# A change to a kernel

A Trainium2 kernel in raw Bass. Each change is traced through the code before it is run; then its result is given, and at the end why.

## The inputs

The reference program's inputs, by name, type and shape:

~~~text
x: float32 [64, 32, 512]
cond_128: float32 [64, 128]
fside_S_0: float32 [32]
L0_cond_W0: float32 [128, 128]
L0_cond_b0: float32 [128]
L0_cond_W1: float32 [128, 128]
L0_cond_b1: float32 [128]
L0_cond_W2: float32 [128, 8]
L0_cond_b2: float32 [8]
L0_cond_weight: float32 [8, 32, 32, 1]
L0_cond_bias_k: float32 [8, 32]
L0_attn_in_proj_w: float32 [10304, 512]
L0_attn_conv_weight: float32 [6144, 4]
L0_attn_conv_bias: float32 [6144]
L0_attn_dt_bias: float32 [64]
L0_attn_A_log: float32 [64]
L0_attn_D: float32 [64]
L0_attn_norm_weight: float32 [4096]
L0_attn_out_proj_w: float32 [512, 4096]
L0_cond2_weight: float32 [32, 8, 9]
L0_cond2_c_weight: float32 [32, 128]
L0_ffn_weight: float32 [512, 512]
L0_ffn_bias: float32 [512]
L0_ffn_centroids: float32 [64, 512]
L0_ffn_assignments: int32 [512]
~~~

## The kernel

This version passes the check below. Parts that the changes do not touch are left out, as marked.

~~~python
from contextlib import ExitStack
import concourse.bass as bass
from concourse import mybir
from concourse.alu_op_type import AluOpType as ALU
F32 = mybir.dt.float32
FR = mybir.dt.float32r
I32 = mybir.dt.int32
ACT = mybir.ActivationFunctionType
AX = mybir.AxisListType
NT = 16
NS = 32
XP = 520
RW = 3
RO = 2
C_ID, C_U, C_GM, C_WM, C_ONE, C_R, C_V, C_B4, C_T16, C_IOTA, C_END = 0, 128, 256, 384, 512, 640, 768, 800, 804, 820, 821
P_CW, P_CB, P_D, P_NW, P_B0, P_B1, P_DTB, P_AL, P_FS, P_END = 0, 192, 240, 272, 304, 305, 306, 307, 308, 309
ATANH = (0.3333333366025886, 0.19999853166420317, 0.14296178984803795, 0.10853288028800023, 0.11612164156967222)
GELU_IN = 128 + 128 + 64 + 8
class Queue:
    def __init__(self, book, step=1):
        self.items, self.book = [], book
    def wait(self, kind, key):
        self.items.append(("wait", kind, key))
    def op(self, fn, kind=None, key=None, step=1):
        if kind is not None:
            events = self.book.setdefault(kind, {})
            assert key not in events, (kind, key)
            events[key] = (len(events) + 1) * step
        self.items.append(("op", fn, kind, step))
    def emit(self, eng, sems):
        seen = {}
        for it in self.items:
            if it[0] == "wait":
                v = self.book[it[1]][it[2]]
                if seen.get(it[1], 0) < v:
                    eng.wait_ge(sems[it[1]], v)
                    seen[it[1]] = v
            else:
                ins = it[1](eng)
                if it[2] is not None:
                    ins.then_inc(sems[it[2]], it[3])
def adaln_attn_ffn_kernel(nc, x, emb, gin, b2, wbank, biask, w_in, w_dt, w_out, prm, cst, cw4, ctxw,
                          w_ffn, b_ffn, asg, x2s, out):
    ctx = ExitStack()
    with ctx:
        def sb(name, shape, dt=F32):
            return ctx.enter_context(nc.sbuf_tensor(name, shape, dt))
# ... lines 48 to 68 left out
        pb = sb("pb", [128, 576])
        xb = sb("xb", [64, 448], FR)
        cb = sb("cb", [128, 2, 512])
        big = sb("big", [128, 9216])
        xs = big[:, 0:2048].rearrange("p (j t) -> p j t", j=4)
        gate = big[:, 2048:4096].rearrange("p (j t) -> p j t", j=4)
        xsd = big[:, 4096:6144].rearrange("p (j t) -> p j t", j=4)
        Mb = big[:, 6144:7168].rearrange("p (b h q t) -> p b h q t", b=2, h=8, q=2)
        Bs = big[:, 8192:8704]
        Cs = big[:, 8704:9216]
        dtx = sb("dtx", [128, 2, 512])
        Lt = sb("Lt", [128, 1024])
        gmt = sb("gmt", [128, 2, 64])
        csel = sb("csel", [64, 128])[:, :]
        y = sb("y", [128, 2, 512])
        yq = sb("yq", [128, 512])
        yg = sb("yg", [128, 512])
        ysum = sb("ysum", [128, 256])
        yss = sb("yss", [128, 2, 128])
        vr = sb("vr", [128, 4])
        rs = sb("rs", [128, 4])
        mh = sb("mh", [128, 2])
        C = sb("C", [128, C_END])
        P = sb("P", [128, P_END])
        AW = sb("AW", [128, NT, 32])
# ... lines 94 to 103 left out
        PS = ctx.enter_context(nc.psum_tensor("PS", [128, 8, 512], F32))
        PP, PT, PG, PY, PO = (0, 1, 4), 2, 3, (5, 6), (7, 7, 5, 6)
        SEG = (7, 6)
# ... lines 107 to 111 left out
        abl2 = xb[:, 192:448].rearrange("p (b t) -> p b t", b=2)
        def bc(a, *shape):
            return a.to_broadcast(list(shape))
        sp.op(lambda e: e.dma_start(gin_t, gin), "ld_g", 0, 16)
# ... lines 116 to 133 left out
        def load_w(u, m):
            q = 10 * u + m
            if q >= RW:
                qq = q - RW
                sp.wait("w_lo", (qq // 10, qq % 10))
                sp.wait("w_hi", (qq // 10, qq % 10))
            sp.op(lambda e: e.dma_start(rw[:, q % RW, :], w_in[(10 * (u % 8) + m)]), f"ld_w{q % RW}", (u, m), 16)
        def load_o(u, j):
            q = 4 * u + j
            if q >= RO:
                qq = q - RO
                sp.wait("o_lo", (qq // 4, qq % 4))
                sp.wait("o_hi", (qq // 4, qq % 4))
            sp.op(lambda e: e.dma_start(ro[:, q % RO, :], w_out[4 * (u % 8) + j]), f"ld_o{q % RO}", (u, j), 16)
        def split_w_hi(u, m):
            q = 10 * u + m
            act.wait(f"ld_w{q % RW}", (u, m))
            if u >= 1:
                act.wait("proj", (2 * u - 1, m))
            act.op(lambda e: e.copy(wh[:, m, :], rw[:, q % RW, :]), "w_hi", (u, m))
        def split_w_lo(u, m):
            q = 10 * u + m
            pool.wait("w_hi", (u, m))
            pool.op(lambda e: e.tensor_tensor(wl[:, m, :], rw[:, q % RW, :], f(wh[:, m, :]), ALU.subtract), "w_lo", (u, m))
        def split_o_hi(u, j):
            q, c = 4 * u + j, P_NW + 4 * (u % 8) + j
            act.wait(f"ld_o{q % RO}", (u, j))
            if u >= 1:
                act.wait("O", (2 * u - 1, 3))
            act.op(lambda e: e.mul(oh[:, j, :], ro[:, q % RO, :], P[:, c:c + 1]), "o_hi", (u, j))
        def split_o_lo(u, j):
            q, c = 4 * u + j, P_NW + 4 * (u % 8) + j
            dve.wait("o_hi", (u, j))
            dve.op(lambda e: e.scalar_tensor_tensor(out=ol[:, j, :], in0=ro[:, q % RO, :], scalar=P[:, c:c + 1],
                                                    in1=f(oh[:, j, :]), op0=ALU.mult, op1=ALU.subtract), "o_lo", (u, j))
# ... lines 169 to 172 left out
        def keep_busy(times):
            pe.wait("ones", 0)
            for _ in range(times):
                pe.op(lambda e: e.matmul(PS[:, PP[0], :], yh[:, 0, 0:128], yh[:, 0, :], start=True, stop=True))
# ... lines 177 to 224 left out
        dve.op(lambda e: e.tensor_copy(big[:, 4096:4224], PS[:, PY[0], 0:128]), "mx", 0)
        dve.wait("mix", 1)
        dve.op(lambda e: e.tensor_copy(attT, PS[0:8, PY[1], 0:64]), "mx", 1)
        keep_busy(1)
        pe.wait("mx", 1)
        pe.op(lambda e: e.matmul(PS[0:64, PG, 64:96], attT, bkt, start=True, stop=True), "mix", 2)
        def mixing_weights_pool(c):
            pool.wait("mx", 0)
            pool.wait("ld_wb", 0)
            tmp = big[:, 1024 * c:1024 * c + 1024].rearrange("p (t o k) -> p t o k", t=4, o=32)
            pool.op(lambda e: e.tensor_tensor(
                tmp, bc(attr[:, 4 * c:4 * c + 4, :].rearrange("p t (o k) -> p t o k", o=1), 128, 4, 32, 8),
                bc(wb.rearrange("p (u o) k -> p u o k", u=1), 128, 4, 32, 8), ALU.mult), "mxp", (c, 8))
            for k in (4, 2, 1):
                dst = tmp[:, :, :, 0:k] if k > 1 else AW[:, 4 * c:4 * c + 4, :].rearrange("p t (o k) -> p t o k", k=1)
                pool.wait("mxp", (c, 2 * k))
                pool.op(lambda e, k=k, dst=dst: e.tensor_tensor(dst, tmp[:, :, :, 0:k], tmp[:, :, :, k:2 * k], ALU.add),
                        "mxp", (c, k))
        def mixing_weights_part(T, c):
            n = c - T
            attp = PS[:, PY[0], 0:128].rearrange("p (t k) -> p t k", t=16)
            tmp = big[:, 256 * T:256 * c].rearrange("p (t o k) -> p t o k", t=n, o=32)
            dve.op(lambda e: e.tensor_tensor(
                tmp, bc(attp[:, T:c, :].rearrange("p t (o k) -> p t o k", o=1), 128, n, 32, 8),
                bc(wb.rearrange("p (u o) k -> p u o k", u=1), 128, n, 32, 8), ALU.mult), "mxt", T)
            dve.wait("mxt", T)
            dve.op(lambda e: e.tensor_reduce(AW[:, T:c, :], tmp, AX.X, ALU.add), "awt", T)
        def bias_split():
            dve.wait("mix", 2)
            dve.op(lambda e: e.tensor_copy(agbh, PS[0:64, PG, 64:96]), "mx", 2)
            dve.wait("mx", 2)
            dve.op(lambda e: e.tensor_tensor(agbl, PS[0:64, PG, 64:96], f(agbh), ALU.subtract), "mx", 3)
        def context_pe():
            pe.wait("ld_cx", 0)
            pe.wait("mx", 0)
            pe.op(lambda e: e.matmul(PS[:, PG, 128:192], yq[:, 0:128], eT, start=True, stop=True), "cx", 0)
        def side_inputs():
            dve.wait("ld_c4", 0)
            dve.op(lambda e: e.tensor_tensor(w4[:, :, :].rearrange("p q o -> p (q o)"), y[:, 1, 0:96], C[:, C_WM:C_WM + 96],
                                             ALU.mult), "w4", 0)
            cxt = yq[:, 128:192].rearrange("p (t b) -> p t b", b=4)
            dve.wait("cx", 0)
            dve.op(lambda e: e.tensor_tensor(cxt, PS[:, PG, 128:192].rearrange("p (t b) -> p t b", b=4),
                                             bc(C[:, C_B4:C_B4 + 4].rearrange("p (o b) -> p o b", o=1), 128, 16, 4), ALU.mult),
                   "cxm", 0)
            dve.wait("cxm", 0)
            dve.op(lambda e: e.tensor_reduce(yq[:, 192:208], cxt, AX.X, ALU.add), "cxm", 1)
            dve.wait("cxm", 1)
            dve.op(lambda e: e.tensor_scalar(cxb[:, :], yq[:, 192:208], P[:, P_FS:P_FS + 1], None, ALU.add), "cxm", 2)
        def dt_weights():
            act.wait("ld_wd", 0)
            act.op(lambda e: e.copy(wdh[:, :], cb[:, 0, 0:256]), "wd", 0)
            dve.wait("wd", 0)
            dve.op(lambda e: e.tensor_tensor(wdl[:, :], cb[:, 0, 0:256], f(wdh[:, :]), ALU.subtract), "wdl", 0)
        def decay_rates():
            dve.wait("ld_p", 0)
            dve.op(lambda e: e.tensor_scalar(s4[:, 0:1], P[:, P_AL:P_AL + 1], 80.0, None, ALU.min), "al", 0)
            act.wait("al", 0)
            act.op(lambda e: e.activation(s4[:, 1:2], s4[:, 0:1], ACT.Exp), "rate", 0)
            dve.wait("rate", 0)
            dve.op(lambda e: e.tensor_scalar(scol[:, :], s4[:, 1:2], -1.0, None, ALU.mult), "al", 1)
        def X_bank(T):
            return (PT, PO[0], PY[1], PP[2], PY[0], PO[0], PY[1], PY[0])[T] if T < 8 else PT
        def X_dve(T):
# ... lines 289 to 292 left out
            dve.op(lambda e: e.tensor_tensor(
                bd.rearrange("p (b o) -> p b o", b=4), bc(AW[:, T:T + 1, :], 128, 4, 32),
                bc(C[:, C_B4:C_B4 + 4].rearrange("p (b o) -> p b o", o=1), 128, 4, 32), ALU.mult), "bd", T)
            dve.wait("mx", 3)
            for b, src, kind in ((abh2, agbh, "ab"), (abl2, agbl, "abl")):
                dve.op(lambda e, b=b, src=src: e.tensor_tensor(
# ... lines 299 to 317 left out
        def X_split(T, dst_h=None):
            a = 128 * (T % 8)
            src = PS[:, X_bank(T), :].rearrange("p (k t) -> p k t", k=4)
            act.wait("X", T)
            act.op(lambda e: e.copy(xh[:, :, a:a + 128], src), "xh", T)
            dve.wait("xh", T)
            dve.op(lambda e: e.tensor_tensor(xl[:, :, a:a + 128], src, f(xh[:, :, a:a + 128]), ALU.subtract), "xl", T)
        def D_bank(b):
            return PT
# ... lines 327 to 340 left out
        def D_chain(b):
            d, x = pb[:, 0:256], pb[:, 256:512]
            bias = P[0:64, P_DTB:P_DTB + 1]
            count = [0]
            def step(fn):
                if count[0]:
                    dve.wait("dch", (b, count[0] - 1))
                dve.op(fn, "dch", (b, count[0]))
                count[0] += 1
# ... lines 350 to 363 left out
            def add_two():
                dve.wait("de", b)
                step(lambda e: e.tensor_scalar(da[:, :], x, 2.0, None, ALU.add))
            def plus_max():
                dve.wait("dre", (b, 1))
                step(lambda e: e.scalar_tensor_tensor(out=dr[:, :], in0=dr[:, :], scalar=2.0, in1=d, op0=ALU.mult, op1=ALU.add))
            def last():
                dve.wait("al", 1)
                dve.wait("dch", (b, count[0] - 1))
                dve.op(lambda e: e.tensor_scalar(da[:, :], dr[:, :], scol[:, :], -120.0, ALU.mult, ALU.max), "dsp", b)
# ... lines 374 to 380 left out
            fns.append(lambda e: e.scalar_tensor_tensor(out=dr[:, :], in0=x, scalar=1.0, in1=da[:, :], op0=ALU.add, op1=ALU.mult))
            return [first, add_two] + [lambda fn=fn: step(fn) for fn in fns] + [plus_max, last]
        def DT_pe(b, free):
            pe.wait("dsp", b)
            for w in free:
                pe.wait(*w)
            for i, src in enumerate((dr[:, 0:128], dr[:, 128:256], da[:, 0:128], da[:, 128:256])):
                fn = lambda e, i=i, src=src: e.transpose(PS[:, SEG[0], 128 * i:128 * i + 128], src, ident)
                pe.op(fn, "DT", b) if i == 3 else pe.op(fn)
        def DT_split(b):
            a = 4 * (b % 2)
            turned = lambda t: t[:, a:a + 4, :].rearrange("p (r i) c -> p i r c", r=2)
            dt, av_ = (PS[:, SEG[0], k:k + 256].rearrange("p (i r c) -> p i r c", i=2, r=2) for k in (0, 256))
            act.wait("DT", b)
            act.op(lambda e: e.copy(turned(dtt), dt), "dtt", b)
            act.op(lambda e: e.copy(turned(ah), av_), "ah", b)
            dve.wait("ah", b)
            dve.op(lambda e: e.tensor_tensor(turned(al), av_, f(turned(ah)), ALU.subtract), "alo", b)
        shared = [("cxm", 0)]
        def who(n):
            return n // 16, (n % 16) // 2, n % 2
        def proj(n, m):
            half, g, tb = who(n)
            u, q, a = n // 2, 10 * n + m, 512 * (n % 2)
            pe.wait("w_hi", (u, m))
            pe.wait("w_lo", (u, m))
            pe.wait("xl", 4 * (2 * half + tb) + 3)
            if q >= 3:
                pn, pm_ = divmod(q - 3, 10)
                if pm_ < 6:
                    pe.wait("tap", (pn, pm_, 2))
                else:
                    pe.wait("ev", (pn, pm_))
            elif q == 2:
                pe.wait("xl", 3)
            bank = PP[q % 3]
            i = 0
            for k in range(4):
                for w, v in ((wh, xh), (wh, xl), (wl, xh)):
                    fn = lambda e, k=k, w=w, v=v, i=i: e.matmul(PS[:, bank, :], w[:, m, 128 * k:128 * k + 128],
                                                                v[:, k, a:a + 512], start=(i == 0), stop=(i == 11))
                    pe.op(fn, "proj", (n, m)) if i == 11 else pe.op(fn)
                    i += 1
        def evac(n, m):
# ... lines 425 to 428 left out
            if m < 6:
                z = 6 * n + m
                if z >= 2:
                    act.wait("silu", divmod(z - 2, 6))
                c = 6 * g + m
                if z == 0:
                    act.wait("mx", 1)
                    act.wait("wd", 0)
                    act.wait("mix", 2)
# ... lines 438 to 450 left out
            for i, d in enumerate((1, 2, 3)):
                w = P[:, P_CW + 4 * c + 3 - d:P_CW + 4 * c + 4 - d]
                dve.op(lambda e, d=d, w=w: e.scalar_tensor_tensor(out=cv[:, :, d:32], in0=pv[:, :, 0:32 - d], scalar=w,
                                                                  in1=cv[:, :, d:32], op0=ALU.mult, op1=ALU.add),
                       "tap", (n, m, i))
                if i < 2:
                    dve.wait("tap", (n, m, i))
        def silu(n, m):
            z = 6 * n + m
            act.wait("tap", (n, m, 2))
            if m < 2:
                if n >= 1:
                    act.wait("G", (n - 1, 3))
                dst = (Bs, Cs)[m]
            else:
                if n >= 1:
                    act.wait("T", (n - 1, 3))
                    act.wait("xsd", (n - 1, 3))
                else:
                    act.wait("mxp", (1, 1))
                dst = xs[:, m - 2, :]
            act.op(lambda e: e.activation(dst, cb[:, z % 2, :], ACT.Silu), "silu", (n, m))
        def xsd_op(n, j):
            half, g, tb = who(n)
            act.wait("silu", (n, 2 + j))
            act.wait(*(("y", (n - 1, 3)) if n >= 1 else ("mxp", (3, 1))))
            c = P_D + 4 * g + j
            act.op(lambda e: e.mul(xsd[:, j, :], xs[:, j, :], P[:, c:c + 1]), "xsd", (n, j))
        def av(n):
            half, g, tb = who(n)
            b = 2 * half + tb
            pool.wait("dtt", b)
            pool.wait("ah", b)
            pool.wait("alo", b)
            if n >= 1:
                pool.wait("O", (n - 1, 3))
            for src, dst, kind in ((ah, avh, "avh"), (al, avl, "avl")):
                pool.op(lambda e, src=src, dst=dst: e.tensor_tensor(
                    dst.rearrange("p (i h t) -> p i h t", i=4, h=8),
                    bc(f(src[:, 4 * tb:4 * tb + 4, 8 * g:8 * g + 8]).rearrange("p i (h o) -> p i h o", o=1), 128, 4, 8, 32),
                    bc(C[:, C_V:C_V + 32].rearrange("p (a b t) -> p a b t", a=1, b=1), 128, 4, 8, 32), ALU.mult), kind, n)
        def seg(n):
# ... lines 493 to 497 left out
            for r in range(2):
# ... lines 499 to 503 left out
                else:
                    pe.wait("xl", 5 + r)
                pe.op(lambda e, r=r: e.matmul(PS[:, SEG[r], :], uf[:, :], avh[:, 512 * r:512 * r + 512], start=True, stop=False))
                pe.op(lambda e, r=r: e.matmul(PS[:, SEG[r], :], uf[:, :], avl[:, 512 * r:512 * r + 512], start=False, stop=True),
                      "seg", (n, r))
        def expo(n):
            for r in range(2):
                act.wait("seg", (n, r))
                if n >= 1:
                    act.wait("M", (n - 1, 3))
                act.op(lambda e, r=r: e.activation(Lt[:, 512 * r:512 * r + 512], PS[:, SEG[r], :], ACT.Exp), "L", (n, r))
        def A(n, i):
            z, a = 4 * n + i, 128 * i
            if i == 0 and n in block_at:
                pe.wait("dre", (block_at[n], 1))
            for m in range(6):
                pe.wait("silu", (n, m))
            if z >= 1:
                pe.wait("dtx", divmod(z - 1, 4))
            if z == 0:
                pe.wait("alo", 0)
            for j in range(4):
                fn = lambda e, j=j: e.transpose(PS[:, PT, 128 * j:128 * j + 128], xs[:, j, a:a + 128], ident)
                pe.op(fn, "T", (n, i)) if j == 3 else pe.op(fn)
            pe.wait(*shared[0])
            shared[0] = ("Gm", (n, i))
            pe.op(lambda e: e.matmul(PS[:, PG, 128 * (i % 2):128 * (i % 2) + 128], Bs[:, a:a + 128], Cs[:, a:a + 128],
                                     start=True, stop=True), "G", (n, i))
        def A_dve(n, i):
            half, g, tb = who(n)
            z, r = 4 * n + i, i % 2
            dve.wait("T", (n, i))
            dve.wait("dtt", 2 * half + tb)
            if z >= 2:
                dve.wait("Y", divmod(z - 2, 4))
            dve.op(lambda e: e.tensor_tensor(
                dtx[:, r, :].rearrange("p (h c) -> p h c", h=8), PS[:, PT, :].rearrange("p (h c) -> p h c", h=8),
                bc(dtt[:, 4 * tb + i, 8 * g:8 * g + 8].rearrange("p (h o) -> p h o", o=1), 128, 8, 64), ALU.mult), "dtx", (n, i))
            dve.wait("G", (n, i))
            if z >= 2:
                dve.wait("M", divmod(z - 2, 4))
            for q in range(2):
                p, c = slice(64 * q, 64 * q + 64), 64 * q
                fn = lambda e, p=p, c=c: e.tensor_tensor(gmt[p, r, :], PS[p, PG, 128 * r + c:128 * r + c + 64],
                                                         C[p, C_GM + c:C_GM + c + 64], ALU.mult)
                dve.op(fn, "Gm", (n, i)) if q else dve.op(fn)
        def M_dve(n, i):
            r = i % 2
            if i >= 2 or n >= 1:
                dve.wait("Y", divmod(4 * n + i - 2, 4))
            dve.wait("L", (n, i // 2))
            dve.wait("Gm", (n, i))
            dve.op(lambda e: e.tensor_tensor(
                Mb[:, r], bc(Lt[:, 256 * i:256 * i + 256].rearrange("p (h o t) -> p h o t", h=8, o=1), 128, 8, 2, 32),
                bc(gmt[:, r, :].rearrange("p (o q t) -> p o q t", o=1, q=2), 128, 8, 2, 32), ALU.mult), "M", (n, i))
        def Y(n, i):
            z, r = 4 * n + i, i % 2
            pe.wait("M", (n, i))
            pe.wait("dtx", (n, i))
            if i == 2:
                pe.wait("y", (n, 1))
            if i == 0:
                pe.wait("L", (n, 1))
                if n >= 1:
                    pe.wait("acc", (n - 1, 3))
                else:
                    pe.wait("xl", 7)
            for h in range(8):
                for q in range(2):
                    c, p = 64 * (h % 2), slice(64 * q, 64 * q + 64)
                    fn = lambda e, h=h, q=q, c=c, p=p: e.matmul(
                        PS[c:c + 64, PY[q], 256 * r + 64 * (h // 2):256 * r + 64 * (h // 2) + 64],
                        dtx[p, r, 64 * h:64 * h + 64], Mb[p, r, h], start=True, stop=True)
                    pe.op(fn, "Y", (n, i)) if h == 7 and q else pe.op(fn)
        def y_dve(n, i):
            z, r, a = 4 * n + i, i % 2, 128 * i
            dve.wait("Y", (n, i | 1))
            for j in range(4):
                dve.wait("xsd", (n, j))
            if z == 0:
                dve.wait("cx", 0)
            if z == 1:
                dve.wait("w4", 0)
            if z >= 2:
                dve.wait("yq", divmod(z - 2, 4))
                dve.wait("yg", divmod(z - 2, 4))
            dve.op(lambda e: e.tensor_tensor(y[:, r, :].rearrange("p (j q t) -> p j q t", j=4, q=2),
                                             PS[:, PY[0]:PY[0] + 2, 256 * r:256 * r + 256].rearrange("p q (j t) -> p j q t", j=4),
                                             xsd[:, :, a:a + 128].rearrange("p j (q t) -> p j q t", q=2), ALU.add), "y", (n, i))
            dve.wait("y", (n, i))
            for m in range(6, 10):
                dve.wait("ev", (n, m))
            if z >= 1:
                dve.wait("yl", divmod(z - 1, 4))
            dve.op(lambda e: e.tensor_tensor(yg[:, :].rearrange("p (j t) -> p j t", j=4),
                                             y[:, r, :].rearrange("p (j t) -> p j t", j=4),
                                             gate[:, :, a:a + 128], ALU.mult), "yg", (n, i))
        def y_act(n, i):
            z, r = 4 * n + i, i % 2
            act.wait("y", (n, i))
            if z == 0:
                act.wait("cxm", 2)
            if z >= 1:
                act.wait("ys1", divmod(z - 1, 4))
            act.op(lambda e: e.activation(yq[:, :], y[:, r, :], ACT.Square), "yq", (n, i))
            act.wait("yg", (n, i))
            act.wait("seg", (n, 1))
            if z >= 2:
                act.wait("O", divmod(z - 2, 4))
            act.op(lambda e: e.copy(yh[:, r, :], yg[:, :]), "yh", (n, i))
        def y_pool(n, i):
            z, r = 4 * n + i, i % 2
            pool.wait("yq", (n, i))
            if z >= 1:
                pool.wait("ys2", divmod(z - 1, 4))
            pool.op(lambda e: e.tensor_tensor(ysum[:, :], yq[:, 0:256], yq[:, 256:512], ALU.add), "ys1", (n, i))
            pool.wait("ys1", (n, i))
            if z >= 2:
                pool.wait("S", divmod(z - 2, 4))
            pool.op(lambda e: e.tensor_tensor(yss[:, r, :], ysum[:, 0:128], ysum[:, 128:256], ALU.add), "ys2", (n, i))
            pool.wait("yh", (n, i))
            pool.op(lambda e: e.tensor_tensor(yl[:, r, :], yg[:, :], f(yh[:, r, :]), ALU.subtract), "yl", (n, i))
        def S(n, i):
            z, r = 4 * n + i, i % 2
            pe.wait("ys2", (n, i))
            pe.wait(*shared[0])
            shared[0] = ("var", (n, i))
            pe.op(lambda e: e.matmul(PS[:, PG, 256 + 128 * r:384 + 128 * r], yss[:, r, :], C[:, C_ONE:C_ONE + 128],
                                     start=True, stop=True), "S", (n, i))
        def rstd_dve(n, i):
            z, r = 4 * n + i, i % 2
            dve.wait("S", (n, i))
            if z >= 4:
                dve.wait("rs", divmod(z - 4, 4))
            dve.op(lambda e: e.tensor_scalar(vr[:, i:i + 1], PS[:, PG, 256 + 128 * r:257 + 128 * r], 1.0 / 512.0, 1e-5,
                                             ALU.mult, ALU.add), "var", (n, i))
        def rstd_pool(n, i):
            z = 4 * n + i
            pool.wait("var", (n, i))
            pool.wait("mh", 0)
            if z >= 4:
                pool.wait("acc", divmod(z - 4, 4))
            pool.op(lambda e: e.tensor_tensor(rs[:, i:i + 1], vr[:, i:i + 1], mh[:, 0:1], ALU.pow), "rs", (n, i))
        def O(n, i):
            z, r, u = 4 * n + i, i % 2, n // 2
            pe.wait("yh", (n, i))
            pe.wait("yl", (n, i))
            pe.wait("o_lo", (u, 3))
            if i == 0:
                pe.wait("L", (n, 0))
            elif i == 1:
                pe.wait("acc", (n, 0))
            else:
                pe.wait("y", (n, 3))
            q = 0
            for j in range(4):
                for v, w in ((yh, oh), (yh, ol), (yl, oh)):
                    fn = lambda e, j=j, v=v, w=w, q=q: e.matmul(PS[:, PO[i], :], v[:, r, 128 * j:128 * j + 128], w[:, j, :],
                                                                start=(q == 0), stop=(q == 11))
                    pe.op(fn, "O", (n, i)) if q == 11 else pe.op(fn)
                    q += 1
        def add_out(n, i):
            half, g, tb = who(n)
            T, r = 8 * half + 4 * tb + i, i % 2
            dve.wait("O", (n, i))
            dve.wait("rs", (n, i))
            dve.wait("X", T)
            if n >= 2 and g >= 1:
                dve.wait("acc", (n - 2, i))
            dve.op(lambda e: e.scalar_tensor_tensor(out=acc[:, T, 4:516], in0=PS[:, PO[i], :], scalar=rs[:, i:i + 1],
                                                    in1=acc[:, T, 4:516], op0=ALU.mult, op1=ALU.add), "acc", (n, i))
        dve.wait("ld_wb", 0)
        dve.wait("mx", 0)
        mixing_weights_part(0, 1)
        bias_split()
# ... lines 679 to 682 left out
        for T in range(4):
            X_pe(T, [("mx", 1)] if T else [("sx", 0)])
            keep_busy((4, 1, 1, 0)[T])
            if T == 0:
                X_split(0)
                X_dve(2)
                split_w_hi(0, 0)
            if T == 1:
                X_dve(3)
                dt_weights()
            if T >= 1:
                X_split(T)
                split_w_hi(0, T)
        context_pe()
        keep_busy(4)
        pool.wait("bd", 3)
        for T in range(4):
            split_w_lo(0, T)
        mixing_weights_pool(1)
        decay_rates()
        pace0 = (0, 4, 3, 3, 3, 0, 0, 1, 4, 4)
        pace = (0, 0, 1, 1, 3, 0, 0, 1, 4, 4)
        block_at = {0: 1, 15: 2, 16: 3}
        def X_tile(T, n):
            free = [{4: ("mx", 0), 5: ("xl", 1), 6: ("xl", 2), 7: ("xl", 4)}.get(T, ("xl", T - 1))]
            if n >= 1:
                free.append(("dtx", (n - 1, 3)))
            X_pe(T, free)
            X_split(T)
        chain = []
        def stage(n):
            real, prev = n < NS, n >= 1
            b = block_at.get(n)
            if n == 0:
                chain.extend(D_chain(0))
            for m in range(10 if real else 7):
                lag = 1
                if n == 0 and m == 1:
                    X_dve(4)
                    X_dve(5)
                if n + 1 in block_at and n >= 1 and m in (6, 7):
                    X_dve(4 * block_at[n + 1] + m - 6)
                if b is not None and m in (3, 4):
                    X_dve(4 * b + m - 1)
                if prev:
                    when = dict(O=(1, 3, 4, 5), rstd=(2, 4, 5, 6), acc=(2, 4, 5, 6)) if real else dict(O=(1, 2, 3, 4), rstd=(2, 3, 4, 5),
                                                                                                   acc=(2, 3, 4, 5))
                    at = lambda kind: [i for i in range(4) if when[kind][i] == m]
                    for i in at("rstd"):
                        rstd_dve(n - 1, i)
                        rstd_pool(n - 1, i)
                    for i in {0: (0,), 1: (1,), 3: (2, 3)}.get(m, ()):
                        y_dve(n - 1, i)
                        y_act(n - 1, i)
                        y_pool(n - 1, i)
                    if m <= 1:
                        A_dve(n - 1, m + 2)
                        M_dve(n - 1, m + 2)
                    for i in at("acc"):
                        add_out(n - 1, i)
                if real:
                    if m == 6:
                        av(n)
                        if n == 0:
                            side_inputs()
                    if m == 8:
                        A_dve(n, 0)
                    if m == 9:
                        M_dve(n, 0)
                        A_dve(n, 1)
                        M_dve(n, 1)
                for _ in range((pace0 if n == 0 else pace)[m]):
                    if chain:
                        chain.pop(0)()
                if real:
                    proj(n, m)
                    if n == 0 and m == 0:
                        D_pe(0, [("xl", 0)])
                    evac(n, m)
                    if n == 0 and m < 6:
                        split_w_hi(0, m + 4)
                        split_w_lo(0, m + 4)
                    if m < 6:
                        taps(n, m)
                    if 1 <= m <= 6:
                        silu(n, m - 1)
                    if m == 6:
                        xsd_op(n, 0)
                        xsd_op(n, 1)
                    if m in (7, 8):
                        xsd_op(n, m - 5)
                    if n % 2 == 0 and 5 <= m <= 8:
                        split_o_hi(n // 2, m - 5)
                    if n % 2 == 0 and m >= 6:
                        split_o_lo(n // 2, m - 6)
                    if n % 2 == 1 and n < NS - 1:
                        split_w_hi(n // 2 + 1, m)
                        split_w_lo(n // 2 + 1, m)
                if n == 0 and m in (2, 3):
                    mixing_weights_pool(m)
                if n == 0 and m == 5:
                    DT_pe(0, [("xl", 5)])
                    DT_split(0)
                if n - 1 in block_at and m == 5:
                    assert not chain
                    DT_pe(block_at[n - 1], [("acc", (n - 1, 1))])
                    DT_split(block_at[n - 1])
                if b is not None:
                    if 1 <= m - lag <= 4:
                        X_tile(4 * b + m - 1 - lag, n)
                    if m == 6:
                        D_pe(b, [("xl", 4 * b + 3)])
                        chain.extend(D_chain(b))
                if prev:
                    if m == 2:
                        Y(n - 1, 2)
                        Y(n - 1, 3)
                    for i in at("O"):
                        O(n - 1, i)
                        S(n - 1, i)
                if real:
                    if m == 7:
                        seg(n)
                        expo(n)
                    if m >= 7:
                        A(n, m - 7)
                    if m == 9:
                        Y(n, 0)
                        Y(n, 1)
                if prev and m == 0:
                    A(n - 1, 3)
                if n == NS:
# ... lines 815 to 821 left out
        def last_acc(T):
            return ("acc", (16 * (T // 8) + 14 + (T // 4) % 2, T % 4))
        def store_x2(T):
            sp.wait(*last_acc(T))
            sp.wait("pad", 1)
            sp.op(lambda e: e.dma_start(x2s[T], acc[:, T, :]), f"sx{T // 4}", T, 16)
        def G_of(T):
            w = (wh, wl)[(T % 4) // 2][:, :, :].rearrange("p a b -> p (a b)").bitcast(F32)
            return w[:, 2068 * (T % 2):2068 * (T % 2) + 2068].rearrange("p (b c) -> p b c", b=4)
        def load_G(T):
            sp.wait(f"sx{T // 4}", 4 * (T // 4) + 3)
            if T < 4:
                sp.wait("proj", (end_n, 4 if T % 2 == 0 else 8))
            else:
                sp.wait("cv", T - 4)
            for j in range(4):
                src = bass.AP(x2s.tensor, T * 128 * XP + j, [[XP, 32], [32 * XP, 4], [1, 517]])
                sp.op(lambda e, j=j, src=src: e.dma_start(G_of(T)[32 * j:32 * j + 32], src), f"ld_G{T % 4}", (T, j), 16)
# ... lines 840 to 848 left out
        LATE, APART = 10, 2
        def x3_slot(high, T):
            if T < LATE:
                return (xhf if high else xlf)[:, 2304 + 512 * (T % 3):2816 + 512 * (T % 3)]
            if T < LATE + 4:
                return (oh if high else ol)[:, T - LATE, :]
            return (yh if high else yl)[:, T - LATE - 4, :]
# ... lines 856 to 877 left out
        sp.op(lambda e: e.dma_start(raws[3], w_ffn[3]), "ld_f3", 0, 16)
        sp.wait("silu", (end_n, 5))
        sp.op(lambda e: e.dma_start(bB, b_ffn), "ld_bf", 0, 16)
        sp.wait("T", (end_n, 3))
# ... lines 882 to 886 left out
        def weights2(k):
            act.wait(f"ld_f{k}", 0)
            act.wait("proj", (end_n, 9))
            act.op(lambda e: e.copy(fh[:, k, :], raws[k]), "fh", k)
            pool.wait("fh", k)
            pool.op(lambda e: e.tensor_tensor(fl[:, k, :], raws[k], f(fh[:, k, :]), ALU.subtract), "fl", k)
        def one_hot():
            dve.wait("ld_as", 0)
            dve.op(lambda e: e.tensor_copy(asf, asi), "oh0", 0)
            dve.wait("oh0", 0)
            dve.wait("M", (end_n, 3))
            dve.op(lambda e: e.tensor_scalar(ohf, asf, C[0:64, C_IOTA:C_IOTA + 1], None, ALU.is_equal), "oh1", 0)
            dve.op(lambda e: e.memset(pmx[:, :], 0.0), "pm", -1)
        spots = [big[:, 2048 + 512 * T:2560 + 512 * T] for T in range(14)] + [dtx[:, 0, :], dtx[:, 1, :]]
        qs = sb("qs", [128, NT])
        def conv2(T):
# ... lines 903 to 908 left out
            G = G_of(T)
# ... lines 910 to 914 left out
        def x3_act(T):
            act.wait("cv", T)
            if T >= 2:
                act.wait("xt", T - 2)
            else:
                act.wait("T", (end_n, 3))
            act.op(lambda e: e.activation(xs[:, T % 2, :], PS[:, PP[T % 2], :], ACT.Identity, bias=cxb[:, T:T + 1]), "x3", T)
        def turn(T):
            pe.wait("x3", T)
            if T >= 1:
                pe.wait("x3l", T - 1)
            else:
                pe.wait("dtx", (end_n, 3))
            for k in range(4):
                fn = lambda e, k=k: e.transpose(PS[:, PT, 128 * k:128 * k + 128], xs[:, T % 2, 128 * k:128 * k + 128], ident)
                pe.op(fn, "xt", T) if k == 3 else pe.op(fn)
        def x3_split(T):
            act.wait("xt", T)
            if T >= LATE:
                act.wait("O", (end_n, 3))
            elif T >= 3:
                act.wait("ff", (T - 3, 0))
            act.op(lambda e: e.copy(x3_slot(True, T), PS[:, PT, :]), "x3h", T)
            dve.wait("x3h", T)
            dve.op(lambda e: e.tensor_tensor(x3_slot(False, T), PS[:, PT, :], f(x3_slot(True, T)), ALU.subtract), "x3l", T)
        FB = ((SEG[0], PP[2]), PY)
        def ffn_bank(T, c):
            if c == 0 and T >= LATE + 2:
                return (PP[0], PP[1], FB[0][1], FB[1][1])[T - LATE - 2]
            return FB[T % 2][c]
# ... lines 945 to 964 left out
        def dense(T, c):
            a, b = ((0, 288), (288, 512))[c]
            dve.wait("ff", (T, c))
            if T == 0:
                dve.wait("yh", (end_n, 3))
                dve.wait("Y", (end_n, 3))
            if c == 1:
                dve.wait("se", T)
            dve.op(lambda e: e.tensor_tensor(spots[T][:, a:b], PS[:, ffn_bank(T, c), 0:b - a], bB[:, a:b], ALU.add), "dn", (T, c))
        def ffn_ops(T):
# ... lines 975 to 980 left out
            if T >= 1:
                dve.wait("fn", T - 1)
                dve.wait("q", T - 1)
            dve.op(lambda e: e.tensor_reduce(s4[:, 0:1], lgt, AX.X, ALU.max), "fm", T)
            dve.wait("fm", T)
            dve.op(lambda e: e.tensor_scalar(nm, s4[:, 0:1], -10.0, None, ALU.mult), "fn", T)
            act.wait("fn", T)
            if T >= 2:
                act.wait("pm", T - 2)
# ... lines 990 to 1050 left out
        def stored(T, kind):
            last_store[0] = T
            sp.wait(kind, T)
            sp.op(lambda e: e.dma_start(out[T], acc[:, T, 4:516]), "st", T, 16)
        def finish(T):
            dve.wait("rsel", 0)
            dve.wait("res", T)
            dve.wait(f"sx{T // 4}", 4 * (T // 4) + 3)
            dve.op(lambda e: e.copy_predicated(acc[:, T, 4:516], rsel.bitcast(I32), spots[T]), "fin", T)
            stored(T, "fin")
        def finish_late(T):
            d = spots[T]
            dense(T, 0)
            dve.wait("rsel", 0)
            dve.wait("dn", (T, 0))
            dve.op(lambda e: e.scalar_tensor_tensor(out=d, in0=d, scalar=qs[:, T:T + 1], in1=rsel, op0=ALU.mult, op1=ALU.mult), "sel", T)
            pool.wait("sel", T)
            pool.wait(f"sx{T // 4}", 4 * (T // 4) + 3)
            pool.op(lambda e: e.tensor_tensor(acc[:, T, 4:516], acc[:, T, 4:516], d, ALU.add), "add", T)
            stored(T, "add")
        def finish_apart(T):
            d = spots[T]
            pool.wait("rows", 0)
            pool.wait("res", T)
            pool.wait(f"sx{T // 4}", 4 * (T // 4) + 3)
            pool.op(lambda e: e.tensor_tensor(d, d, rows, ALU.mult), "sel2", T)
            pool.wait("sel2", T)
            pool.op(lambda e: e.tensor_tensor(acc[:, T, 4:516], acc[:, T, 4:516], d, ALU.add), "add", T)
            stored(T, "add")
# ... lines 1080 to 1094 left out
        sems = {k: ctx.enter_context(nc.semaphore("s_" + k)) for k in book}
# ... lines 1096 to 1101 left out
def kernel(x, cond_128, fside_S_0, L0_cond_W0, L0_cond_b0, L0_cond_W1, L0_cond_b1, L0_cond_W2, L0_cond_b2,
# ... lines 1103 to 1108 left out
    A = np.asarray
# ... lines 1110 to 1113 left out
    b2 = np.tile(A(L0_cond_b2)[None, :], (64, 1))
    wbank = np.tile(A(L0_cond_weight)[..., 0].transpose(2, 1, 0).reshape(32, 256), (4, 1))
    wi = A(L0_attn_in_proj_w)
    def lay(rows):
        return wi[rows].T.reshape(4, 128, 128).transpose(1, 0, 2).reshape(128, 512)
    rows = []
    for g in range(8):
        rows += [8192 + 128 * g, 9216 + 128 * g] + [4096 + 512 * g + 128 * j for j in range(4)] + [512 * g + 128 * j for j in range(4)]
    w_in = np.stack([lay(slice(r, r + 128)) for r in rows])
    w_dt = wi[10240:10304].T.reshape(4, 128, 64).transpose(1, 0, 2).reshape(128, 256)
    w_out = A(L0_attn_out_proj_w).T.reshape(32, 128, 512)
    cw, cb = A(L0_attn_conv_weight), A(L0_attn_conv_bias)
    cc = []
    for g in range(8):
        cc += [4096 + 128 * g, 5120 + 128 * g] + [512 * g + 128 * j for j in range(4)]
    cwp = np.stack([cw[c:c + 128] for c in cc], axis=1).reshape(128, 192)
    cbp = np.stack([cb[c:c + 128] for c in cc], axis=1)
    Dp = np.repeat(A(L0_attn_D), 64).reshape(32, 128).T
    nw = A(L0_attn_norm_weight).reshape(32, 128).T
    dtb = np.tile(A(L0_attn_dt_bias), 2)[:, None]
    alog = np.tile(A(L0_attn_A_log), 2)[:, None]
    prm = cat([cwp, cbp, Dp, nw, A(L0_cond_b0)[:, None], A(L0_cond_b1)[:, None], dtb, alog, np.tile(A(fside_S_0), 4)[:, None]], axis=1)
    p = np.arange(128)
    s = p % 32
    seq = p // 32
    same = seq[:, None] == seq[None, :]
    cst = np.zeros((128, C_END), np.float32)
    cst[:, C_ID:C_ID + 128] = np.eye(128)
    cst[:, C_U:C_U + 128] = same & (p[:, None] > p[None, :])
    cst[:, C_GM:C_GM + 128] = same & (p[None, :] >= p[:, None])
    m4 = (s[:, None] // 8) == (np.arange(32)[None, :] // 8)
    cst[:, C_WM:C_WM + 96] = cat([m4, m4, m4 & (seq[:, None] == 3)], axis=1)
    cst[:, C_ONE:C_ONE + 128] = 1.0
    b = np.arange(64)
    cst[:64, C_R:C_R + 128] = (b[:, None] % 4) == seq[None, :]
    cst[:, C_V:C_V + 32] = s[:, None] <= np.arange(32)[None, :]
    cst[:, C_B4:C_B4 + 4] = seq[:, None] == np.arange(4)[None, :]
    cst[:64, C_T16:C_T16 + 16] = (b[:, None] // 4) == np.arange(16)[None, :]
    cst[:, C_IOTA] = p
    w2 = A(L0_cond2_weight)
    wt = np.tile(w2.transpose(1, 2, 0), (4, 1, 1))
    cw4 = np.concatenate([np.stack([wt[:, j], wt[:, 4 + j], wt[:, 8]], axis=1) for j in range(4)]).reshape(128, 96)
    ctxw = np.tile(A(L0_cond2_c_weight).T, (1, 4))
    w_ffn = cat([A(L0_ffn_weight).T, A(L0_ffn_centroids).T], axis=1).reshape(4, 128, 576)
    b_ffn = np.tile(cat([A(L0_ffn_bias), np.zeros(64, np.float32)])[None, :], (128, 1))
    asg = np.tile(A(L0_ffn_assignments)[None, :], (64, 1))
    arrays = dict(x=xa, emb=embT, gin=gin, b2=b2, wbank=wbank, biask=A(L0_cond_bias_k), w_in=w_in, w_dt=w_dt, w_out=w_out,
                  prm=prm, cst=cst, cw4=cw4, ctxw=ctxw, w_ffn=w_ffn, b_ffn=b_ffn, asg=asg)
    nc = bacc.Bacc("TRN2", target_bir_lowering=False, num_devices=1, dynamic_dma_scratch_size=1024)
    maps, args = {}, []
    for name, a in arrays.items():
        a = np.ascontiguousarray(a)
        maps[f"in_{name}"] = a
        args.append(nc.dram_tensor(f"in_{name}", a.shape, mybir.dt.from_np(a.dtype), kind="ExternalInput").ap())
    o = nc.dram_tensor("out_x", (16, 128, 512), F32, kind="ExternalOutput").ap()
    x2s = nc.dram_tensor("x2s", (16, 128, XP), F32, kind="Internal").ap()
# ... lines 1170 to 1173 left out
~~~

## The check

Each version is built for the chip and then run in the instruction-level simulator with its race detector on. The run must end, and the outputs must be finite and agree with the reference within bounds. A version can fail by a data race, a semaphore race, a deadlock, NaN or inf, wrong values, a read of memory that it has not written, or a refusal by the build. The simulator fills memory that was never written with NaN and refuses most reads of bytes that still belong to an earlier tile.

## Change 1, to the kernel above

~~~diff
--- before.py
+++ after.py
@@ -78,7 +78,7 @@
         Cs = big[:, 8704:9216]
         dtx = sb("dtx", [128, 2, 512])
         Lt = sb("Lt", [128, 1024])
-        gmt = sb("gmt", [128, 2, 64])
+        gmt = sb("gmt", [128, 4, 64])
         csel = sb("csel", [64, 128])[:, :]
         y = sb("y", [128, 2, 512])
         yq = sb("yq", [128, 512])
@@ -460,7 +460,7 @@
             act.wait("tap", (n, m, 2))
             if m < 2:
                 if n >= 1:
-                    act.wait("G", (n - 1, 3))
+                    act.wait("G", n - 1)
                 dst = (Bs, Cs)[m]
             else:
                 if n >= 1:
@@ -525,10 +525,25 @@
             for j in range(4):
                 fn = lambda e, j=j: e.transpose(PS[:, PT, 128 * j:128 * j + 128], xs[:, j, a:a + 128], ident)
                 pe.op(fn, "T", (n, i)) if j == 3 else pe.op(fn)
+        def G_all(n):
+            pe.wait("silu", (n, 0))
+            pe.wait("silu", (n, 1))
             pe.wait(*shared[0])
-            shared[0] = ("Gm", (n, i))
-            pe.op(lambda e: e.matmul(PS[:, PG, 128 * (i % 2):128 * (i % 2) + 128], Bs[:, a:a + 128], Cs[:, a:a + 128],
-                                     start=True, stop=True), "G", (n, i))
+            shared[0] = ("Gm", n)
+            for i in range(4):
+                for q in range(4):
+                    a = 128 * i + 32 * q
+                    fn = lambda e, i=i, q=q, a=a: e.matmul(PS[32 * q:32 * q + 32, PG, 32 * i:32 * i + 32], Bs[:, a:a + 32],
+                                                           Cs[:, a:a + 32], start=True, stop=True)
+                    pe.op(fn, "G", n) if i == 3 and q == 3 else pe.op(fn)
+        def G_mask(n):
+            dve.wait("G", n)
+            if n >= 1:
+                dve.wait("M", (n - 1, 3))
+            dve.op(lambda e: e.tensor_tensor(
+                gmt[:, :, :].rearrange("p i (q t) -> p i q t", q=2),
+                bc(PS[:, PG, 0:128].rearrange("p (i o t) -> p i o t", i=4, o=1), 128, 4, 2, 32),
+                bc(C[:, C_GM:C_GM + 64].rearrange("p (o q t) -> p o q t", o=1, q=2), 128, 4, 2, 32), ALU.mult), "Gm", n)
         def A_dve(n, i):
             half, g, tb = who(n)
             z, r = 4 * n + i, i % 2
@@ -539,23 +554,15 @@
             dve.op(lambda e: e.tensor_tensor(
                 dtx[:, r, :].rearrange("p (h c) -> p h c", h=8), PS[:, PT, :].rearrange("p (h c) -> p h c", h=8),
                 bc(dtt[:, 4 * tb + i, 8 * g:8 * g + 8].rearrange("p (h o) -> p h o", o=1), 128, 8, 64), ALU.mult), "dtx", (n, i))
-            dve.wait("G", (n, i))
-            if z >= 2:
-                dve.wait("M", divmod(z - 2, 4))
-            for q in range(2):
-                p, c = slice(64 * q, 64 * q + 64), 64 * q
-                fn = lambda e, p=p, c=c: e.tensor_tensor(gmt[p, r, :], PS[p, PG, 128 * r + c:128 * r + c + 64],
-                                                         C[p, C_GM + c:C_GM + c + 64], ALU.mult)
-                dve.op(fn, "Gm", (n, i)) if q else dve.op(fn)
         def M_dve(n, i):
             r = i % 2
             if i >= 2 or n >= 1:
                 dve.wait("Y", divmod(4 * n + i - 2, 4))
             dve.wait("L", (n, i // 2))
-            dve.wait("Gm", (n, i))
+            dve.wait("Gm", n)
             dve.op(lambda e: e.tensor_tensor(
                 Mb[:, r], bc(Lt[:, 256 * i:256 * i + 256].rearrange("p (h o t) -> p h o t", h=8, o=1), 128, 8, 2, 32),
-                bc(gmt[:, r, :].rearrange("p (o q t) -> p o q t", o=1, q=2), 128, 8, 2, 32), ALU.mult), "M", (n, i))
+                bc(gmt[:, i, :].rearrange("p (o q t) -> p o q t", o=1, q=2), 128, 8, 2, 32), ALU.mult), "M", (n, i))
         def Y(n, i):
             z, r = 4 * n + i, i % 2
             pe.wait("M", (n, i))
@@ -732,6 +739,8 @@
                         rstd_dve(n - 1, i)
                         rstd_pool(n - 1, i)
                     for i in {0: (0,), 1: (1,), 3: (2, 3)}.get(m, ()):
+                        if i == 2 and real:
+                            G_mask(n)
                         y_dve(n - 1, i)
                         y_act(n - 1, i)
                         y_pool(n - 1, i)
@@ -741,6 +750,8 @@
                     for i in at("acc"):
                         add_out(n - 1, i)
                 if real:
+                    if m == 3 and not prev:
+                        G_mask(n)
                     if m == 6:
                         av(n)
                         if n == 0:
@@ -797,6 +808,9 @@
                     if m == 2:
                         Y(n - 1, 2)
                         Y(n - 1, 3)
+                if real and m == 2:
+                    G_all(n)
+                if prev:
                     for i in at("O"):
                         O(n - 1, i)
                         S(n - 1, i)
@@ -1140,7 +1154,8 @@
     cst = np.zeros((128, C_END), np.float32)
     cst[:, C_ID:C_ID + 128] = np.eye(128)
     cst[:, C_U:C_U + 128] = same & (p[:, None] > p[None, :])
-    cst[:, C_GM:C_GM + 128] = same & (p[None, :] >= p[:, None])
+    t = np.arange(64)
+    cst[:, C_GM:C_GM + 64] = (t[None, :] // 32 == seq[:, None] % 2) & (t[None, :] % 32 >= s[:, None])
     m4 = (s[:, None] // 8) == (np.arange(32)[None, :] // 8)
     cst[:, C_WM:C_WM + 96] = cat([m4, m4, m4 & (seq[:, None] == 3)], axis=1)
     cst[:, C_ONE:C_ONE + 128] = 1.0
~~~

### Trace

1. The diff, hunk by hunk.
- `gmt` grows from [128, 2, 64] to [128, 4, 64]: SBUF, 512 more bytes per partition.
- `silu` for m < 2 waits `("G", n - 1)` in place of `("G", (n - 1, 3))`.
- `A` keeps its transposes into bank PT and loses the PG matmul. New `G_all(n)`: sixteen matmuls into PS[32q:32q+32, PG, 32i:32i+32], one `G` event per n. New `G_mask(n)`: one DVE product into `gmt`, one `Gm` event per n.
- `A_dve` loses its `G` and `M` waits and the two masked products.
- `M_dve` waits `("Gm", n)` and reads `gmt[:, i, :]`.
- `stage`: `G_mask(n)` on DVE at m = 3, before `y_dve(n-1, 2)` if prev, otherwise under `m == 3 and not prev`. `G_all(n)` on PE at m = 2.
- Host: the mask in C_GM becomes 64 columns wide.

2. Space and operands. The growth of 512 bytes is small. Each `G_all` matmul has stationary `Bs[:, a:a+32]` and moving `Cs[:, a:a+32]`, K = 128, M = 32, N = 32, with output starts at partitions 0, 32, 64, 96. The Trainium skill (TensorE) allows those four starts as column tiles. All four use the full 128 rows, so no two different row tiles meet in the bank. Each matmul has start=True. That clears bits only, and nothing accumulates in PG, so the finished blocks keep their data. `G_mask` has one PSUM input and one SBUF input, which is legal for VectorE.

3. Is the mask right? For p = 32·seq + s, the old code took columns 64·(p//64) to +63 with the mask same sequence and t ≥ s. The new block at partition p, columns 32i + t, holds B(128i+32·seq+s)·C(128i+32·seq+t). The constant keeps half `t // 32 == seq % 2` and `t % 32 >= s`. At p = 100 (seq 3, s = 4) the old code kept column 96+t, position 32+t of 64. The new one keeps half 1, position 32+t. The values agree.

4. Middle trip, n = 5. PE, m = 1: `S(4, 0)` sets `shared` to ("var", (4, 0)). DVE, m = 2: `rstd_dve(4, 0)` produces that event. PE, m = 2: `Y(4, 2)`, `Y(4, 3)`, then `G_all(5)` waits silu (5, 0), silu (5, 1) and var (4, 0), and sets `shared` to ("Gm", 5). DVE, m = 3: `G_mask(5)` waits G 5 and M (4, 3), the latter queued on DVE at m = 1. PE, m = 3: `S(4, 1)` waits Gm 5. PE writes and DVE reads of PG therefore alternate in a chain, and the bank is not shared at one moment. `silu(5, 1)` needs tap (5, 1, 2) from DVE at m = 1, which precedes `G_mask(5)`. No cycle appears among the printed lines here.

5. Reuse of `Bs` and `Cs`: `silu(n, 0)` waits G n-1, whose increment sits on the last of the sixteen matmuls. The Trainium skill says matmuls complete in program order, so that increment covers all sixteen. Reuse of `gmt`: `G_mask(n)` waits M (n-1, 3), the last reader. Both close.

6. First trip, n = 0. What does `shared` hold when `G_all(0)` is recorded? The initial value is `shared = [("cxm", 0)]`. At n = 0, prev is false, so no `S` runs before m = 2. `A(0, i)`, the former first consumer of `shared`, starts at m = 7 and no longer touches it. So at m = 2 the PE queue receives `pe.wait("silu", (0, 0))`, `pe.wait("silu", (0, 1))`, `pe.wait("cxm", 0)`, then the matmuls with event G 0.

7. Who produces cxm 0? Only `side_inputs`, on DVE: the product `cxt` with event `"cxm", 0`. It is called in `stage` under `if m == 6: av(n)` / `if n == 0: side_inputs()`. An earlier call in a left-out line would record the key twice and trip `assert key not in events`. So the event is issued by DVE in stage 0 at m = 6.

8. Where does DVE stand before that? At m = 3 of stage 0, `if m == 3 and not prev: G_mask(n)` puts `dve.wait("G", 0)` on the DVE queue. In `emit` this becomes `wait_ge(sems["G"], 1)`, since G 0 is the first G event and `seen` for G cannot be satisfied by an earlier one. The wait is real.

9. Joining them: DVE stands at G ≥ 1 at m = 3. PE increments G only after `wait_ge(cxm, 1)` at m = 2. cxm is incremented by a DVE instruction three trips later in the same queue. One instruction stream does not pass its own blocked wait, so neither moves. Could PE skip its wait through `seen`? Only if PE had waited for cxm earlier, and such a wait would itself stand before G 0. Could ACT or Pool raise cxm or G? The printed `op` lines give those kinds only to DVE and PE.

10. Did the passing code avoid this? There `A(0, 0)` waited for cxm 0 at m = 7, while DVE reached its first G wait at m = 8, after `side_inputs` at m = 6. The order was sound, and moving the pair to m = 2 and 3 inverted it. `side_inputs` itself waits cx 0, which `context_pe` queues before stage 0, so it would have been ready if reached.

11. Remaining places. After `S(n-1, 3)` at m = 5, the next stage's `S(n, 0)` waits var (n-1, 3), which DVE issues at m = 6, so that chain is sound. At n = 32 real is false and neither new call is made. Left-out lines of `seg`, `evac` and `taps` could name old `G` or `Gm` keys; that cannot be judged. They cannot remove the cycle of step 9.

12. Ranking: steps 2 to 5 leave no race, value or build fault. The cycle in stage 0, DVE waiting G 0, PE waiting cxm 0, and cxm 0 behind the DVE wait, is certain on every schedule and is met before any output. The forecast is a deadlock.

Verdict before the run: it deadlocks (chance of passing: 2 in 100).

### Result

The version deadlocked.

~~~text
DeadlockException: Deadlock detected!
simulate(): machine quiescent with 59 timeline(s) still parked — deadlock:
  core 0 I-1050: parked on SemWait { wait: SyncWait { sync_type: semaphore, id: 182, ant_name: Some("s_cxm"), wait_mode: sem_ge_imm, wait_value: Some(1), wait_reg: None }, receive_overhead_ns: 29 }
  core 0 I-12564: parked on SemWait { wait: SyncWait { sync_type: semaphore, id: 162, ant_name: Some("s_proj"), wait_mode: sem_ge_imm, wait_value: Some(4), wait_reg: None }, receive_overhead_ns: 4 }
  core 0 I-15648: parked on SemWait { wait: SyncWait { sync_type: semaphore, id: 171, ant_name: Some("s_G"), wait_mode: sem_ge_imm, wait_value: Some(1), wait_reg: None }, receive_overhead_ns: 7 }
[cut]
~~~

## Trying a fix

Steps 6 to 9 found this fault. I-1050, on `s_cxm` for 1, is PE in `G_all(0)`; I-15648, on `s_G` for 1, is DVE in `G_mask(0)`. `s_proj` for 4 likely belongs to a follower. The message is cut. The bank still needs the wait, so its producer must move ahead.

~~~diff
--- before.py
+++ after.py
@@ -263,4 +263,5 @@
             dve.op(lambda e: e.tensor_tensor(w4[:, :, :].rearrange("p q o -> p (q o)"), y[:, 1, 0:96], C[:, C_WM:C_WM + 96],
                                              ALU.mult), "w4", 0)
+        def context_sum():
             cxt = yq[:, 128:192].rearrange("p (t b) -> p t b", b=4)
             dve.wait("cx", 0)
@@ -752,4 +753,5 @@
                 if real:
                     if m == 3 and not prev:
+                        context_sum()
                         G_mask(n)
                     if m == 6:
~~~

DVE now reads the context product and raises `cxm` 0 before it waits for `G` 0. That product needs only `cx` 0, which PE queues before stage 0. The `w4` part and its load wait stay at m = 6, so no new load can block DVE. The risk is a left-out user of `yq[:, 128:208]` between m = 3 and m = 6, or a fault the deadlock hid. The printed chains over PG and `gmt` close, so a pass is likely. Chance of passing: 86 in 100.

The patched version passed the check.

The run confirms that the deadlock is gone and that no fault was hidden behind it; the patched version was not run on a chip. It cures the fault and keeps the whole change. `proj(0, 3)` and later TensorE work now stand behind cxm 0. "its producer must move ahead" is too strong: `G_all(0)` and `G_mask(0)` could instead both follow `side_inputs()` at m = 6, since no printed line needs Gm 0 before `M_dve(0, 0)` at m = 9 (not run). Moving `G_mask(0)` alone would not do: in `X_split(5)`, at m = 3, VectorE waits for xh 5 and ScalarE for X 5, and the TensorE work of tile 5 stands behind `G_all(0)`, which still waits for cxm 0.

## Why change 1 failed

The deciding rule comes from the code: each engine's queue is one in-order stream, and here each queue's wait stood before the increment that the other needed. Before the change, `A(0, 0)` took the cxm wait at m = 7 and VectorE met its first G wait at m = 8, both after `side_inputs`. A chip would hang too: the Trainium skill's page on debugging hangs names unsatisfiable semaphore waits as a cause (not run).

The trace in hindsight. The forecast of a deadlock was right, by the real cause; steps 6 to 9 decided it and hold. Step 11 left open whether hidden lines still named old `G` or `Gm` keys. `emit` looks waited keys up in `book`, and the program reached the simulator, so no such key remained in a wait. The patched version keeps `G_all`, `G_mask` and the new mask, and its pass agrees with steps 2 to 5 in the simulator.

To carry over. When a consumer of a handed-on wait such as `shared` is moved earlier, find where the event it starts from is raised and check that the queue that raises it is not already blocked, directly or through another queue, on the moved instruction, above all in the first stage, where the initial value still stands.
